# A change to a kernel

A Trainium2 kernel in Tile for eight cores. Each change is traced through the code before it is run; then its result is given, and at the end why.

## The inputs

From the reference program:

~~~python
kernel_name = 'mk_macaron_d1_jaxref_r8_2fffa6'
~~~

The reference program's inputs, by name, type and shape, before any split over the cores:

~~~text
L0_attn_hidden_states: bfloat16 [8, 256, 512]
L0_attn_Wq: bfloat16 [4096, 512]
L0_attn_Wk: bfloat16 [1024, 512]
L0_attn_Wv: bfloat16 [1024, 512]
L0_attn_Wo: bfloat16 [512, 4096]
L0_ffn_router_w: bfloat16 [512, 16]
L0_ffn_router_b: bfloat16 [16]
L0_ffn_router_bias: bfloat16 [16]
L0_ffn_ew1: bfloat16 [16, 512, 128]
L0_ffn_eb1: bfloat16 [16, 128]
L0_ffn_ew2: bfloat16 [16, 512, 128]
L0_ffn_eb2: bfloat16 [16, 128]
L0_ffn_ew3: bfloat16 [16, 128, 512]
L0_ffn_eb3: bfloat16 [16, 512]
L0_ffn_sw1: bfloat16 [512, 256]
L0_ffn_sb1: bfloat16 [256]
L0_ffn_sw2: bfloat16 [512, 256]
L0_ffn_sb2: bfloat16 [256]
L0_ffn_sw3: bfloat16 [256, 512]
L0_ffn_sb3: bfloat16 [512]
~~~

## The kernel

This version passes the check below.

~~~python
import numpy as np
import ml_dtypes
import concourse.tile as tile
import concourse.bass as bass
from concourse import mybir
BF = mybir.dt.bfloat16
F32 = mybir.dt.float32
U32 = mybir.dt.uint32
I32 = mybir.dt.int32
ACTF = mybir.ActivationFunctionType
ALU = mybir.AluOpType
AX = mybir.AxisListType
ET = mybir.EngineType
S, E, H, KV, D = 256, 512, 32, 8, 128
NE, INTER, SI = 16, 128, 256
WARM0, WARM1, WARM2, WARM3 = 44, 4, 28, 5
NS = 5
SCALE = 1.0 / float(np.sqrt(D))
NEG = -1e30
WHY = "an index that max_index found in a row of 16"
WHYN = "a count of 16 flags"
def input_shard_spec():
    return {"L0_attn_hidden_states": (("core_a", "core_b", "hbm"), None, None)}
def kernel(tc, ins, outs):
    nc = tc.nc
    out = outs[0]
    x_in = ins["L0_attn_hidden_states"]
    def I(k):
        h = ins["L0_ffn_" + k]
        return h[tuple(slice(None) for _ in h.shape)]
    Wq, Wk, Wv, Wo = (ins["L0_attn_W" + c] for c in "qkvo")
    inv = 1.0 / (10000.0 ** (np.arange(0, D, 2, dtype=np.float32) / D))
    ang = np.arange(S, dtype=np.float32)[None, :] * inv[:, None]
    ang = np.concatenate([ang, ang], 0)
    sgn = np.concatenate([np.ones((64, 1)), -np.ones((64, 1))], 0)
    tabs = np.stack([np.cos(ang), np.sin(ang) * sgn], 1).astype(ml_dtypes.bfloat16)
    tabs_d = nc.inline_tensor(tabs, name="rope_tabs")
    ii = np.arange(128)
    mA = np.where(ii[None, :] >= ii[:, None], 0.0, NEG)
    mB = np.where(ii[None, :] <= ii[:, None], 0.0, NEG)
    eye = np.eye(128)
    io = np.concatenate([np.tile(np.arange(16)[None], (128, 1)), np.arange(128)[:, None], np.full((128, 1), -0.5)], 1)
    cst = np.concatenate([eye, np.ones((128, 16)), 2 * eye, io, 0.5 * eye, 4 * eye], 1).astype(ml_dtypes.bfloat16)
    cst_d = nc.inline_tensor(cst, name="cst_tab")
    msk = np.concatenate([np.tile(mA, 4), np.tile(mB, 4)], 1).astype(ml_dtypes.bfloat16)
    msk_d = nc.inline_tensor(msk, name="msk_tab")
    with (
        tc.sbuf_pool(name="w", bufs=1) as W,
        tc.sbuf_pool(name="a", bufs=1) as A,
        tc.sbuf_pool(name="t", bufs=2) as T,
        tc.psum_pool(name="ps", bufs=4) as PS,
        tc.psum_pool(name="tp", bufs=2) as PT,
        tc.psum_pool(name="acc", bufs=2) as PA,
    ):
        zero = W.tile([128, 128], BF, name="zero")
        nc.vector.memset(zero[:], 0.0)
        tiny = W.tile([128, 1], F32, name="tiny")
        nc.scalar.activation(tiny[:], zero[:, 0:1], ACTF.Exp)
        x = [A.tile([128, E], BF, name=f"x{t}") for t in range(2)]
        for t in range(2):
            nc.sync.dma_start(x[t][:], x_in[0, t * 128:(t + 1) * 128, :])
        cs = W.tile([128, 546], BF, name="cs")
        nc.sync.dma_start(cs[:], cst_d[:])
        ident, ones, ident2, identh, ident4 = cs[:, 0:128], cs[:, 128:144], cs[:, 144:272], cs[:, 290:418], cs[:, 418:546]
        rw = W.tile([128, 4, NE], BF, name="rw")
        nc.sync.dma_start(rw[:], I("router_w").rearrange("(p c) e -> p c e", c=4))
        rbb = W.tile([128, 2, NE], BF, name="rbb")
        nc.sync.dma_start(rbb[:, 0, :], I("router_b")[None, :].broadcast_to([128, NE]))
        nc.sync.dma_start(rbb[:, 1, :], I("router_bias")[None, :].broadcast_to([128, NE]))
        iot = W.tile([128, 18], F32, name="iot")
        nc.gpsimd.tensor_copy(iot[:], cs[:, 272:290])
        iota, iotap = iot[:, 0:16], iot[0:16, 16:17]
        mhalf_t = W.tile([128, 1], F32, name="mhalf")
        nc.vector.memset(mhalf_t[:], -0.5)
        mhalf = mhalf_t[:]
        sb = W.tile([2, 2, 128], BF, name="sb")
        nc.gpsimd.dma_start(sb[:, 0, :], I("sb1").rearrange("(a b) -> a b", b=128))
        nc.gpsimd.dma_start(sb[:, 1, :], I("sb2").rearrange("(a b) -> a b", b=128))
        sw1 = W.tile([128, 4, SI], BF, name="sw1")
        sw2 = W.tile([128, 4, SI], BF, name="sw2")
        sw3 = W.tile([128, 2, E], BF, name="sw3")
        nc.sync.dma_start(sw1[:], I("sw1").rearrange("(p c) i -> p c i", c=4))
        nc.sync.dma_start(sw2[:], I("sw2").rearrange("(p c) i -> p c i", c=4))
        nc.sync.dma_start(sw3[:], I("sw3").rearrange("(k p) e -> p k e", p=128))
        eb = W.tile([16, 2, 128], BF, name="eb")
        nc.sync.dma_start(eb[:, 0, :], I("eb1"))
        nc.sync.dma_start(eb[:, 1, :], I("eb2"))
        b3 = W.tile([17, E], BF, name="b3")
        nc.sync.dma_start(b3[0:16, :], I("eb3"))
        nc.sync.dma_start(b3[16:17, :], I("sb3")[None, :])
        b3x2 = W.tile([17, E], BF, name="b3x2")
        msk_t = W.tile([128, 1024], BF, name="msk")
        mask = [msk_t[:, 0:512], msk_t[:, 512:1024]]
        tabs_t = W.tile([128, 2, S], BF, name="tabs")
        big = W.tile([128, 3, NE, E], BF, name="big")
        bigf = big[:].rearrange("p a b c -> p (a b c)")
        WvT = bigf[:, 0:4096].rearrange("p (c n) -> p c n", c=4)
        WkT = bigf[:, 4096:8192].rearrange("p (c n) -> p c n", c=4)
        WqT = [bigf[:, 8192 + 2048 * g:8192 + 2048 * (g + 1)].rearrange("p (c n) -> p c n", c=4) for g in range(KV)]
        WoT = W.tile([128, KV, 4, E], BF, name="WoT")
        nc.sync.dma_start_transpose(WvT, Wv[:, :])
        def load_attn_weights():
            nc.sync.dma_start_transpose(WkT, Wk[:, :])
            for g in range(KV + 4):
                if g < KV:
                    nc.sync.dma_start_transpose(WqT[g], Wq[g * 512:(g + 1) * 512, :])
                if g == 0:
                    nc.sync.dma_start(tabs_t[:], tabs_d[:])
                    nc.sync.dma_start(msk_t[:], msk_d[:])
                if g >= 4:
                    nc.sync.dma_start_transpose(WoT[:, g - 4], Wo[:, (g - 4) * 512:(g - 3) * 512])
        def psum(shape, dt, name):
            return PS.tile(shape, dt, name=name, tag="ps")
        def warm(n):
            wp = psum([128, 128], F32, "warm")
            for _ in range(n):
                nc.tensor.matmul(wp[:], lhsT=zero[:], rhs=zero[:], start=True, stop=True)
        warm(WARM0)
        sb_ps = psum([128, 4], F32, "sb_ps")
        for j in range(2):
            nc.tensor.matmul(sb_ps[:, 2 * j:2 * j + 2], lhsT=sb[:, j, :], rhs=ident[0:2, 0:2], start=True, stop=True)
        sbT = W.tile([128, 4], F32, name="sbT")
        nc.vector.tensor_copy(sbT[:], sb_ps[:])
        sbh = W.tile([128, 2], F32, name="sbh")
        nc.vector.tensor_scalar(sbh[:], sb_ps[:, 0:2], 0.5, None, ALU.mult)
        def layernorm_steps(src, strided, dst, eps=1e-5, copy=None):
            st = T.tile([128, 6], F32, name="st")
            nc.vector.bn_stats(st[:], src)
            if copy is not None:
                nc.scalar.copy(copy, src)
                src = copy
            mv = T.tile([128, 2], F32, name="mv")
            nc.vector.bn_aggr(mv[:], st[:])
            ve = T.tile([128, 1], F32, name="ve")
            nc.vector.tensor_scalar(ve[:], mv[:, 1:2], eps, None, ALU.add)
            yield
            rstd = T.tile([128, 1], F32, name="rstd")
            nc.gpsimd.tensor_tensor(rstd[:], ve[:], mhalf, ALU.pow)
            yield
            xn = T.tile([128, E], BF, name="xn")
            nc.vector.tensor_scalar(xn[:], src, mv[:, 0:1], rstd[:], ALU.subtract, ALU.mult)
            yield
            tp = PT.tile([128, 4, 128], BF, name="tpx", tag="tp")
            for c in range(4):
                src_c = xn[:].rearrange("p (q c) -> p c q", c=4)[:, c, :] if strided else xn[:, c * 128:(c + 1) * 128]
                nc.tensor.transpose(tp[:, c, :], src_c, ident)
            yield
            nc.vector.tensor_copy(dst, tp[:])
            yield
        class FFN:
            def __init__(self, srcs, tag, resident, copies=None, steps=False):
                self.steps = self.route(srcs, tag, resident, copies or [None] * len(srcs))
                self.hs = [[] for _ in srcs]
                self.acc = [None] * len(srcs)
                if not steps:
                    for _ in self.steps:
                        pass
            def route(self, srcs, tag, resident, copies):
                self.nt, self.tag, self.resident = nt, _, _ = len(srcs), tag, resident
                self.n = n = 128 * nt
                self.xT = A.tile([128, 4, n], BF, name="xT_" + tag)
                self.gT = A.tile([17, n], BF, name="gT_" + tag)
                lns = [layernorm_steps(srcs[t], True, self.xT[:, :, t * 128:(t + 1) * 128], copy=copies[t]) for t in range(nt)]
                for _ in range(5):
                    for ln in lns:
                        next(ln)
                    yield
                lg = psum([128, nt, NE], F32, "lg")
                for t in range(nt):
                    for c in range(4):
                        nc.tensor.matmul(lg[:, t, :], lhsT=self.xT[:, c, t * 128:(t + 1) * 128], rhs=rw[:, c, :],
                                         start=(c == 0), stop=(c == 3))
                yield "logits"
                l = T.tile([128, nt, NE], F32, name="l" + str(nt))
                nc.vector.tensor_tensor(l[:], lg[:], rbb[:, 0:1, :].broadcast_to([128, nt, NE]), ALU.add)
                nm = T.tile([128, nt], F32, name="nm" + str(nt))
                nc.vector.tensor_reduce(nm[:], l[:], axis=AX.X, op=ALU.max, negate=True)
                yield
                ex = T.tile([128, nt, NE], F32, name="ex" + str(nt))
                sm = T.tile([128, nt], F32, name="sm" + str(nt))
                for t in range(nt):
                    nc.scalar.activation(ex[:, t, :], l[:, t, :], ACTF.Exp, bias=nm[:, t:t + 1], accum_out=sm[:, t:t + 1])
                yield
                rs = T.tile([128, nt], F32, name="rs" + str(nt))
                nc.vector.reciprocal(rs[:], sm[:])
                sc = T.tile([128, nt, NE], F32, name="sc" + str(nt))
                m8 = T.tile([128, nt, 8], F32, name="m8" + str(nt))
                i8 = T.tile([128, nt, 8], U32, name="i8" + str(nt))
                for t in range(nt):
                    nc.vector.scalar_tensor_tensor(sc[:, t, :], ex[:, t, :], rs[:, t:t + 1], rbb[:, 1, :], ALU.mult, ALU.add)
                for t in range(nt):
                    nc.vector.max(m8[:, t, :], sc[:, t, :])
                for t in range(nt):
                    nc.vector.max_index(i8[:, t, :], m8[:, t, :], sc[:, t, :])
                oh = T.tile([128, nt, 2, NE], BF, name="oh" + str(nt))
                nc.vector.tensor_tensor(oh[:], iota[:, None, None, :].broadcast_to([128, nt, 2, NE]),
                                        i8[:, :, 0:2, None].broadcast_to([128, nt, 2, NE]), ALU.is_equal)
                nz = T.tile([128, nt, NE], BF, name="nz" + str(nt))
                nc.vector.tensor_tensor(nz[:], oh[:, :, 0, :], oh[:, :, 1, :], ALU.add)
                yield
                cn = psum([16, NE], F32, "cn")
                for t in range(nt):
                    nc.tensor.matmul(cn[:], lhsT=ones, rhs=nz[:, t, :], start=(t == 0), stop=(t == nt - 1))
                gab = T.tile([128, nt, 2, NE], F32, name="gab" + str(nt))
                nc.vector.tensor_tensor(gab[:], oh[:], m8[:, :, 0:2, None].broadcast_to([128, nt, 2, NE]), ALU.mult)
                gate = T.tile([128, nt, 17], BF, name="gate" + str(nt))
                nc.gpsimd.memset(gate[:, :, 16:17], 1.0)
                nc.vector.tensor_tensor(gate[:, :, 0:16], gab[:, :, 0, :], gab[:, :, 1, :], ALU.add)
                yield "counted"
                key = T.tile([16, NE], F32, name="key")
                nc.vector.scalar_tensor_tensor(key[:], cn[:], 32.0, iota[0:16, :], ALU.mult, ALU.add)
                self.ixlo = A.tile([16, 8], U32, name="ixlo_" + tag)
                self.idx = idx = A.tile([16, 16], U32, name="idx_" + tag)
                k8 = T.tile([16, 8], F32, name="k8")
                nc.vector.max(k8[:], key[:])
                nc.vector.max_index(self.ixlo[:], k8[:], key[:])
                self.regs = {}
                key2 = T.tile([16, NE], F32, name="key2")
                nc.vector.match_replace(key2[:], k8[:], key[:], -1.0)
                self.nf = T.tile([16, NE], F32, name="nf")
                nact = T.tile([16, 1], F32, name="nact")
                nc.vector.tensor_scalar(self.nf[:], key[:], 31.5, 0.0, ALU.is_gt, ALU.add, accum_out=nact[:])
                k8b = T.tile([16, 8], F32, name="k8b")
                nc.vector.max(k8b[:], key2[:])
                self.ni = A.tile([16, 1], I32, name="ni_" + tag)
                nc.vector.tensor_copy(self.ni[:], nact[:])
                nc.vector.max_index(idx[:, 8:16], k8b[:], key2[:])
                nc.vector.tensor_copy(idx[:, 0:8], self.ixlo[:])
                self.P = A.tile([16, 16], BF, name="P_" + tag)
                nc.vector.tensor_scalar(self.P[:], idx[:], iotap, None, ALU.is_equal)
                yield "ranked"
                gps = PT.tile([17, n], BF, name="gps", tag="tp")
                for t in range(nt):
                    nc.tensor.transpose(gps[:, t * 128:(t + 1) * 128], gate[:, t, :], ident)
                self.G = A.tile([128, NE, n], BF, name="G_" + tag, tag={"f1": "qT", "f20": "G", "f21": "kT"}[tag])
                yield
                bps = psum([128, 2, 16], F32, "bps")
                for j in range(2):
                    nc.tensor.matmul(bps[:, j, :], lhsT=eb[:, j, :], rhs=self.P[:], start=True, stop=True)
                nc.vector.tensor_copy(self.gT[:], gps[:])
                yield
                self.bT = A.tile([128, 2, 16], F32, name="bT_" + tag)
                nc.vector.tensor_copy(self.bT[:], bps[:])
                self.bh = A.tile([128, 16], F32, name="bh_" + tag)
                nc.vector.tensor_scalar(self.bh[:], bps[:, 0, :], 0.5, None, ALU.mult)
                self.w = {}
            def load_regs(self, s0, n):
                _, vals = nc.values_load_multi_w_load_instructions(
                    (self.ixlo if s0 + n <= 8 else self.idx)[0:1, s0:s0 + n], engines=[ET.PE] if self.resident else [ET.SP], min_val=0,
                    max_val=NE - 1, skip_runtime_bounds_check_because=WHY)
                for j, v in enumerate(vals):
                    self.regs[s0 + j] = v
                    if self.resident:
                        self.w[s0 + j] = [big[:, k, bass.ds(v, 1), :].rearrange("p o i -> p (o i)") for k in range(3)]
            def load(self, s, e=None):
                e = self.regs[s] if e is None else e
                w = W.tile([128, 3, E], BF, name=f"slot{s}_{self.tag}", tag=f"sl{s}")
                for j, nm in enumerate(("ew1", "ew2")):
                    nc.sync.dma_start(w[:, j, :].rearrange("p (c i) -> p c i", c=4),
                                  I(nm)[bass.ds(e, 1)].rearrange("o (p c) i -> p (o c) i", c=4))
                self.last_load = nc.sync.dma_start(w[:, 2, :], I("ew3")[bass.ds(e, 1)].rearrange("o p e -> p (o e)"))
                self.w[s] = [w[:, k, :] for k in range(3)]
            def gates(self, s0, ns):
                n = self.n
                per = 512 // n
                for s in range(s0, s0 + ns, per):
                    per = min(per, s0 + ns - s)
                    gp = psum([128, per, n], F32, "gp")
                    for j in range(per):
                        nc.tensor.matmul(gp[:, j, :], lhsT=self.P[:, s + j:s + j + 1].broadcast_to([16, 128]),
                                         rhs=self.gT[0:16, :], start=True, stop=True)
                    nc.scalar.copy(self.G[:, s:s + per, :], gp[:])
            def hidden(self, ts, w1, w2, bh, b1, b2, w3, g):
                lo, n = ts[0] * 128, 128 * len(ts)
                hp = psum([128, 2, n], F32, "hp")
                for j, w in enumerate((w1, w2)):
                    for c in range(4):
                        nc.tensor.matmul(hp[:, j, :], lhsT=w(c), rhs=self.xT[:, c, lo:lo + n],
                                         start=(c == 0), stop=(c == 3))
                if not self.resident:
                    s1 = T.tile([128, n], BF, name="s1", bufs=2)
                    nc.scalar.activation(s1[:], hp[:, 0, :], ACTF.Silu, bias=b1)
                    return ts, hp, s1, None, b2, w3, g
                za = T.tile([128, n], F32, name="za", bufs=3)
                nc.scalar.activation(za[:], hp[:, 0, :], ACTF.Identity, bias=b1)
                if g is not None:
                    gz = T.tile([128, n], F32, name="gz", bufs=3)
                    nc.gpsimd.tensor_tensor(gz[:], za[:], g, ALU.mult)
                    za = gz
                th = T.tile([128, n], F32, name="th", bufs=3)
                nc.scalar.activation(th[:], hp[:, 0, :], ACTF.Tanh, bias=bh, scale=0.5)
                return ts, hp, za, th, b2, w3, None
            def hidden_fin(self, unit):
                ts, hp, ag, th, b2, w3, g = unit
                n = 128 * len(ts)
                if th is not None:
                    zz = T.tile([128, n], F32, name="zz", bufs=2)
                    nc.vector.scalar_tensor_tensor(zz[:], th[:], 1.0, ag[:], ALU.add, ALU.mult)
                    ag = zz
                hh = T.tile([128, n], BF, name="hh", tag="hh" if g is not None else "hhs", bufs=4)
                nc.vector.scalar_tensor_tensor(hh[:], hp[:, 1, :], b2, ag[:], ALU.add, ALU.mult)
                if g is not None:
                    hg = T.tile([128, n], BF, name="hg", bufs=5)
                    nc.vector.tensor_tensor(hg[:], hh[:], g, ALU.mult)
                    hh = hg
                for j, t in enumerate(ts):
                    self.hs[t].append((hh[:, j * 128:(j + 1) * 128], w3))
            def down(self, t, stop=False):
                for k, (hh, w3) in enumerate(self.hs[t]):
                    nc.tensor.matmul(self.acc[t][:], lhsT=hh, rhs=w3, start=False,
                                     stop=stop and k == len(self.hs[t]) - 1)
                self.hs[t] = []
            def shared(self, ts, k):
                for t in ts:
                    if self.acc[t] is None:
                        self.acc[t] = PA.tile([128, E], F32, name="facc", tag="acc")
                return self.hidden(ts, lambda c: sw1[:, c, k * 128:(k + 1) * 128], lambda c: sw2[:, c, k * 128:(k + 1) * 128],
                                   sbh[:, k:k + 1], sbT[:, k:k + 1], sbT[:, 2 + k:3 + k], sw3[:, k, :], None)
            def slot(self, ts, s):
                w = self.w[s]
                return self.hidden(ts, lambda c: w[0][:, c * 128:(c + 1) * 128], lambda c: w[1][:, c * 128:(c + 1) * 128],
                                   self.bh[:, s:s + 1], self.bT[:, 0, s:s + 1], self.bT[:, 1, s:s + 1], w[2],
                                   self.G[:, s, ts[0] * 128:(ts[-1] + 1) * 128])
            def any_slot(self, i):
                Ps = T.tile([16, 1], BF, name="Ps")
                nc.vector.tensor_copy(Ps[:], self.P[:, bass.ds(i, 1)])
                bs = T.tile([128, 3], F32, name="bs")
                for j in range(2):
                    nc.vector.tensor_copy(bs[:, j:j + 1], self.bT[:, j, bass.ds(i, 1)])
                nc.vector.tensor_copy(bs[:, 2:3], self.bh[:, bass.ds(i, 1)])
                ix = T.tile([1, 1], U32, name="ix")
                nc.vector.tensor_copy(ix[:], self.idx[0:1, bass.ds(i, 1)])
                e = nc.values_load(ix[0:1, 0:1], engines=[ET.PE] if self.resident else [ET.SP], min_val=0,
                                   max_val=NE - 1, skip_runtime_bounds_check_because=WHY)
                if self.resident:
                    w = [big[:, k, bass.ds(e, 1), :].rearrange("p o i -> p (o i)") for k in range(3)]
                else:
                    self.load("x", e)
                    w = self.w["x"]
                n = self.n
                gp = psum([128, n], F32, "gp")
                nc.tensor.matmul(gp[:], lhsT=Ps[:].broadcast_to([16, 128]), rhs=self.gT[0:16, :], start=True, stop=True)
                g = T.tile([128, n], BF, name="g1")
                nc.scalar.copy(g[:], gp[:])
                ts = list(range(self.nt))
                self.hidden_fin(self.hidden(
                    ts, lambda c: w[0][:, c * 128:(c + 1) * 128], lambda c: w[1][:, c * 128:(c + 1) * 128],
                    bs[:, 2:3], bs[:, 0:1], bs[:, 1:2], w[2], g[:]))
                for t in ts:
                    self.down(t)
            def bias3(self, t, stop=False):
                nc.tensor.matmul(self.acc[t][:], lhsT=self.gT[:, t * 128:(t + 1) * 128], rhs=(b3x2 if self.resident else b3)[:],
                                 start=False, stop=stop)
        x2 = [A.tile([128, E], BF, name=f"x2_{t}") for t in range(2)]
        def rest(fs, ni):
            n_act = nc.values_load(ni[0:1, 0:1], min_val=0, max_val=NE, skip_runtime_bounds_check_because=WHYN)
            with tc.If(n_act > NS):
                for f in fs:
                    held, f.hs = f.hs, [[] for _ in f.hs]
                    if f.resident:
                        f.load_regs(NS, 2)
                    f.gates(NS, 2)
                    for s in range(NS, NS + 2):
                        f.hidden_fin(f.slot(list(range(f.nt)), s))
                        for t in range(f.nt):
                            f.down(t)
                    f.hs = held
                with tc.If(n_act > NS + 2):
                    with tc.For_i(NS + 2, n_act, 1) as i:
                        for f in fs:
                            held, f.hs = f.hs, [[] for _ in f.hs]
                            f.any_slot(i)
                            f.hs = held
        f1 = FFN([x[0][:], x[1][:]], "f1", False, steps=True)
        def f1_route():
            for mark in f1.steps:
                if mark == "logits":
                    with tc.high_priority(-300):
                        sh0 = f1.shared([0, 1], 0)
                        warm(14)
                if mark == "counted":
                    with tc.high_priority(-300):
                        sh1 = f1.shared([0, 1], 1)
                        warm(4)
                if mark == "ranked":
                    f1.hidden_fin(sh0)
            f1.hidden_fin(sh1)
            for t in range(2):
                nc.tensor.matmul(f1.acc[t][:], lhsT=ident2, rhs=x[t][:], start=True, stop=False)
        with tc.manual_schedule(engines={ET.PE}):
            f1_route()
        f1.load_regs(0, NS + 2)
        for s in range(NS + 2):
            f1.load(s)
        with tc.issue_after(f1.last_load.ins):
            load_attn_weights()
        rest([f1], f1.ni)
        xaT = A.tile([128, 4, S], BF, name="xaT")
        with tc.manual_schedule(engines={ET.PE, ET.DVE}):
            f1.gates(0, NS)
            for t in range(2):
                f1.down(t)
                f1.bias3(t)
            units = []
            for s in range(NS):
                if s < 3:
                    warm(WARM1)
                units.append(f1.slot([0, 1], s))
                if s > 0:
                    for t in range(2):
                        f1.down(t)
                    f1.hidden_fin(units[s - 1])
            f1.hidden_fin(units[-1])
            warm(8)
            lns = []
            for t in range(2):
                f1.down(t, stop=True)
                lns.append(layernorm_steps(f1.acc[t][:], False, xaT[:, :, t * 128:(t + 1) * 128], 4e-5, x2[t][:]))
            for k in range(3):
                for ln in lns:
                    next(ln)
            warm(WARM2)
            for ln in lns:
                for _ in ln:
                    pass
        v = A.tile([128, 2, KV * D], BF, name="v")
        for t in range(2):
            for n in range(2):
                pv = psum([128, 512], F32, "pv")
                for c in range(4):
                    nc.tensor.matmul(pv[:], lhsT=xaT[:, c, t * 128:(t + 1) * 128], rhs=WvT[:, c, n * 512:(n + 1) * 512],
                                     start=(c == 0), stop=(c == 3))
                nc.scalar.copy(v[:, t, n * 512:(n + 1) * 512], pv[:])
        cosb = tabs_t[:, 0:1, :].broadcast_to([128, 2, S])
        sinb = tabs_t[:, 1:2, :].broadcast_to([128, 2, S])
        def proj_rope(w, dst, scale, split=1, add_eng=nc.gpsimd):
            pq = psum([128, 2, S], F32, "pq")
            n = S if split == 1 else 128
            for t in range(split):
                for j in range(2):
                    for c in range(4):
                        nc.tensor.matmul(pq[:, j, t * n:(t + 1) * n], lhsT=w[:, c, j * 128:(j + 1) * 128],
                                         rhs=xaT[:, c, t * n:(t + 1) * n], start=(c == 0), stop=(c == 3))
            raw = T.tile([128, 2, S], BF, name="raw", bufs=5)
            nc.scalar.activation(raw[:], pq[:], ACTF.Copy, scale=scale)
            yield
            qc = T.tile([128, 2, S], BF, name="qc", bufs=3)
            nc.vector.tensor_tensor(qc[:], raw[:], cosb, ALU.mult)
            qs = T.tile([128, 2, S], BF, name="qs", bufs=3)
            nc.vector.tensor_tensor(qs[0:64], raw[64:128], sinb[64:128], ALU.mult)
            nc.vector.tensor_tensor(qs[64:128], raw[0:64], sinb[0:64], ALU.mult)
            add_eng.tensor_tensor(dst, qc[:], qs[:], ALU.add)
        kT = A.tile([128, KV, S], BF, name="kT")
        qT = A.tile([128, H, S], BF, name="qT")
        oacc = {}
        x3 = [A.tile([128, E], BF, name=f"x3_{t}") for t in range(2)]
        def k_proj(j, **kw):
            return proj_rope(WkT[:, :, j * 256:(j + 1) * 256], kT[:, 2 * j:2 * j + 2, :], 1.0, 2, **kw)
        def q_proj(g, j, **kw):
            return proj_rope(WqT[g][:, :, j * 256:(j + 1) * 256], qT[:, g * 4 + 2 * j:g * 4 + 2 * j + 2, :], SCALE, **kw)
        def all_of(*gens):
            for gen in gens:
                for _ in gen:
                    pass
        seq = [(g, 0) for g in range(KV)] + [(g, 1) for g in range(KV)]
        N = len(seq)
        sps, nms, prs, pns, pts, ats = {}, {}, {}, {}, {}, {}
        def scores(i):
            g, b = seq[i]
            qs_, ks_ = b * 128, (1 - b) * 128
            sps[i] = sp = psum([128, 4, 128], F32, "sp")
            nc.tensor.matmul(sp[:].rearrange("p h q -> p (h q)"), lhsT=ident, rhs=mask[b], start=True, stop=True)
            for h in range(4):
                nc.tensor.matmul(sp[:, h, :], lhsT=qT[:, g * 4 + h, qs_:qs_ + 128], rhs=kT[:, g, ks_:ks_ + 128],
                                 start=False, stop=True, skip_group_check=True)
        def rowmax(i):
            nms[i] = nmx = T.tile([128, 4], F32, name="nmx", bufs=4)
            nc.vector.tensor_reduce(nmx[:], sps[i][:], axis=AX.X, op=ALU.max, negate=True)
        def expo(i):
            sp = sps.pop(i)
            nmx = nms.pop(i)
            p = T.tile([128, 4, 128], BF, name="p", bufs=3)
            sums = T.tile([128, 4], F32, name="sums", bufs=4)
            for h in range(4):
                nc.scalar.activation(p[:, h, :], sp[:, h, :], ACTF.Exp, bias=nmx[:, h:h + 1],
                                     accum_out=sums[:, h:h + 1])
            prs[i] = p, sums
        def norm(i):
            p, sums = prs.pop(i)
            rec = T.tile([128, 4], F32, name="rec", bufs=4)
            nc.vector.reciprocal(rec[:], sums[:])
            pns[i] = pn = T.tile([128, 4, 128], BF, name="pn", bufs=3)
            for h in (3, 0, 1, 2):
                (nc.gpsimd if seq[i][1] == 1 and h == 3 else nc.vector).tensor_scalar(pn[:, h, :], p[:, h, :], rec[:, h:h + 1], None, ALU.mult)
        def transp(i):
            pn = pns.pop(i)
            pT_ps = PT.tile([128, 4, 128], BF, name="pT_ps", tag="tp")
            for h in (0, 1, 2, 3):
                nc.tensor.transpose(pT_ps[:, h, :], pn[:, h, :], ident)
            pts[i] = pT = T.tile([128, 512], BF, name="pT", bufs=3)
            nc.scalar.copy(pT[:], pT_ps[:].rearrange("p h q -> p (h q)"))
        def av(i):
            g, b = seq[i]
            ps = PT.tile([128, 4, 128], F32, name="av", tag="tp")
            nc.tensor.matmul(ps[:].rearrange("p h q -> p (h q)"), lhsT=v[:, 1 - b, g * 128:(g + 1) * 128], rhs=pts.pop(i)[:],
                             start=True, stop=True)
            ats[i] = aT = T.tile([128, 4, 128], BF, name="aT", bufs=4)
            if b == 0:
                nc.scalar.copy(aT[:], ps[:])
            else:
                nc.vector.tensor_copy(aT[:], ps[:])
        def wo(i):
            g, b = seq[i]
            aT = ats.pop(i)
            if g == 0:
                oacc[b] = PA.tile([128, E], F32, name="oacc", tag="acc")
                nc.tensor.matmul(oacc[b][:], lhsT=identh, rhs=x2[b][:], start=True, stop=False)
            for h in range(4):
                nc.tensor.matmul(oacc[b][:], lhsT=aT[:, h, :], rhs=WoT[:, g, h, :],
                                 start=False, stop=(g == KV - 1 and h == 3))
        def experts(k):
            nm = ("ew1", "ew2", "ew3")[k]
            for e0 in range(0, NE, 4):
                if k < 2:
                    nc.sync.dma_start(big[:, k, e0:e0 + 4, :].rearrange("p e (c i) -> p e c i", c=4),
                                      I(nm)[e0:e0 + 4].rearrange("e (p c) i -> p e c i", c=4))
                else:
                    nc.sync.dma_start(big[:, k, e0:e0 + 4, :], I(nm)[e0:e0 + 4].rearrange("e p n -> p e n"))
        all_of(k_proj(0, add_eng=nc.vector), q_proj(0, 0, add_eng=nc.vector), q_proj(0, 1), q_proj(1, 0), q_proj(1, 1), q_proj(2, 0), q_proj(2, 1))
        f2 = []
        old = []
        units = []
        def route_step(i):
            if f2:
                next(f2[0].steps, None)
        def unit(k):
            units.append(f2[0].shared([0], k) if k < 2 else f2[0].slot([0], k - 2))
        def fin(k):
            f2[0].hidden_fin(units[k])
        def ffn_jobs(i):
            f20 = f2[0]
            if i == N + 1:
                unit(0)
            if i == N + 2:
                nc.tensor.matmul(f20.acc[0][:], lhsT=ident4, rhs=x3[0][:], start=True, stop=False)
                fin(0)
                unit(1)
            if i == N + 3:
                all_of(f20.steps)
                f20.load_regs(0, NS)
                f20.gates(0, NS)
                fin(1)
                f20.down(0)
                unit(2)
        with tc.manual_schedule(engines={ET.PE, ET.Activation, ET.DVE, ET.Pool}):
            for i in range(N + 5):
                gens = []
                if 0 <= i < 3:
                    gens.append(k_proj(i + 1))
                if i + 3 < KV:
                    gens += [q_proj(i + 3, 0), q_proj(i + 3, 1)]
                if i < N:
                    scores(i)
                    rowmax(i)
                    expo(i)
                if 0 <= i - 1 < N:
                    norm(i - 1)
                all_of(*old)
                for gen in gens[:1]:
                    next(gen)
                route_step(i)
                if 0 <= i - 5 < N:
                    wo(i - 5)
                if 0 <= i - 2 < N:
                    transp(i - 2)
                route_step(i)
                for gen in gens[1:]:
                    next(gen)
                old = gens
                if 0 <= i - 3 < N:
                    av(i - 3)
                route_step(i)
                if i == KV:
                    nc.vector.tensor_scalar(b3x2[:], b3[:], 2.0, None, ALU.mult)
                if i == KV + 4:
                    f2.append(FFN([oacc[0][:]], "f20", True, [x3[0][:]], steps=True))
                if i > N:
                    ffn_jobs(i)
                if i in (2, 3, 7):
                    experts((2, 3, 7).index(i))
            f20, f21 = f2[0], FFN([oacc[1][:]], "f21", True, [x3[1][:]], steps=True)
            f2.append(f21)
            def chain():
                next(f21.steps, None)
            chain()
            f20.down(0)
            unit(3)
            chain()
            fin(2)
            unit(4)
            chain()
            f20.down(0)
            fin(3)
            warm(WARM3)
            chain()
            chain()
            unit(5)
            f20.down(0)
            chain()
            fin(4)
            unit(6)
            chain()
            f20.down(0)
            chain()
            fin(5)
            v0 = f21.shared([0], 0)
            nc.tensor.matmul(f21.acc[0][:], lhsT=ident4, rhs=x3[1][:], start=True, stop=False)
            f20.down(0)
            chain()
            chain()
            fin(6)
            v1 = f21.shared([0], 1)
            f20.down(0)
            warm(WARM3)
            chain()
            chain()
            chain()
            chain()
            f21.hidden_fin(v0)
            f21.hidden_fin(v1)
            f21.gates(0, NS)
            f21.down(0)
            all_of(f21.steps)
            f21.bias3(0)
            warm(WARM3)
        mine = [A.tile([128, E], BF, name=f"mine{t}") for t in range(2)]
        every = [WoT[:, 2 * t:2 * t + 2].rearrange("p g h e -> p (g h) e") for t in range(2)]
        nimax = A.tile([16, 1], I32, name="nimax")
        nc.vector.tensor_tensor(nimax[:], f2[0].ni[:], f2[1].ni[:], ALU.max)
        rest(f2, nimax)
        with tc.collective(replica_groups=[list(range(8))], shared_outs=every, sems=2) as cc:
            def send(t):
                cc.remote_dma_broadcast_einops(every[t], mine[t][:], remote_sem=cc.sems[t], repeat="R p f -> S p R f")
            def store(t):
                nc.sync.dma_start(out[:, t * 128:(t + 1) * 128, :].rearrange("r p e -> p r e"), every[t])
            with tc.manual_schedule(engines={ET.PE, ET.Activation, ET.DVE}):
                f21.load_regs(0, NS)
                f20.bias3(0, True)
                nc.scalar.activation(mine[0][:], f20.acc[0][:], ACTF.Copy, scale=0.25)
                send(0)
                units = []
                for s in range(NS):
                    units.append(f21.slot([0], s))
                    f21.down(0)
                    if s > 0:
                        f21.hidden_fin(units[s - 1])
                f21.hidden_fin(units[-1])
                f21.down(0, stop=True)
                nc.scalar.activation(mine[1][:], f21.acc[0][:], ACTF.Copy, scale=0.25)
            send(1)
            cc.wait_inc(cc.sems[0], 16, acquire=[every[0]])
            store(0)
            cc.wait_inc(cc.sems[1], 16, acquire=[every[1]])
            store(1)
~~~

## The check

Each version is built for the chip and then run in the instruction-level simulator with its race detector on. The run must end, and the outputs must be finite and agree with the reference within bounds. A version can fail by a data race, a semaphore race, a deadlock, NaN or inf, wrong values, a read of memory that it has not written, or a refusal by the build. The simulator fills memory that was never written with NaN and refuses most reads of bytes that still belong to an earlier tile. Tile gives a tile its slot at its first write; tiles of one tag take their slots in the order in which the code first writes them, while other ready work may be reordered; a deadlock over slots is found when the kernel is built.

## Change 1, to the kernel above

~~~diff
--- before.py
+++ after.py
@@ -13,7 +13,7 @@
 ET = mybir.EngineType
 S, E, H, KV, D = 256, 512, 32, 8, 128
 NE, INTER, SI = 16, 128, 256
-WARM0, WARM1, WARM2, WARM3 = 44, 4, 28, 5
+WARM0, WARM1, WARM2, WARM3 = 40, 4, 26, 5
 NS = 5
 SCALE = 1.0 / float(np.sqrt(D))
 NEG = -1e30
@@ -116,19 +116,22 @@
             for _ in range(n):
                 nc.tensor.matmul(wp[:], lhsT=zero[:], rhs=zero[:], start=True, stop=True)
         warm(WARM0)
-        sb_ps = psum([128, 4], F32, "sb_ps")
-        for j in range(2):
-            nc.tensor.matmul(sb_ps[:, 2 * j:2 * j + 2], lhsT=sb[:, j, :], rhs=ident[0:2, 0:2], start=True, stop=True)
         sbT = W.tile([128, 4], F32, name="sbT")
-        nc.vector.tensor_copy(sbT[:], sb_ps[:])
         sbh = W.tile([128, 2], F32, name="sbh")
-        nc.vector.tensor_scalar(sbh[:], sb_ps[:, 0:2], 0.5, None, ALU.mult)
-        def layernorm_steps(src, strided, dst, eps=1e-5, copy=None):
+        def shared_bias():
+            sb_ps = psum([128, 4], F32, "sb_ps")
+            for j in range(2):
+                nc.tensor.matmul(sb_ps[:, 2 * j:2 * j + 2], lhsT=sb[:, j, :], rhs=ident[0:2, 0:2], start=True, stop=True)
+            nc.vector.tensor_copy(sbT[:], sb_ps[:])
+            nc.vector.tensor_scalar(sbh[:], sb_ps[:, 0:2], 0.5, None, ALU.mult)
+        def layernorm_steps(src, strided, dst, eps=1e-5, copy=None, on_act=False):
             st = T.tile([128, 6], F32, name="st")
             nc.vector.bn_stats(st[:], src)
             if copy is not None:
                 nc.scalar.copy(copy, src)
                 src = copy
+            if on_act:
+                yield
             mv = T.tile([128, 2], F32, name="mv")
             nc.vector.bn_aggr(mv[:], st[:])
             ve = T.tile([128, 1], F32, name="ve")
@@ -145,7 +148,7 @@
                 src_c = xn[:].rearrange("p (q c) -> p c q", c=4)[:, c, :] if strided else xn[:, c * 128:(c + 1) * 128]
                 nc.tensor.transpose(tp[:, c, :], src_c, ident)
             yield
-            nc.vector.tensor_copy(dst, tp[:])
+            (nc.scalar.copy if on_act else nc.vector.tensor_copy)(dst, tp[:])
             yield
         class FFN:
             def __init__(self, srcs, tag, resident, copies=None, steps=False):
@@ -175,7 +178,7 @@
                 nc.vector.tensor_tensor(l[:], lg[:], rbb[:, 0:1, :].broadcast_to([128, nt, NE]), ALU.add)
                 nm = T.tile([128, nt], F32, name="nm" + str(nt))
                 nc.vector.tensor_reduce(nm[:], l[:], axis=AX.X, op=ALU.max, negate=True)
-                yield
+                yield "maxed"
                 ex = T.tile([128, nt, NE], F32, name="ex" + str(nt))
                 sm = T.tile([128, nt], F32, name="sm" + str(nt))
                 for t in range(nt):
@@ -294,11 +297,13 @@
                 ts, hp, ag, th, b2, w3, g = unit
                 n = 128 * len(ts)
                 if th is not None:
-                    zz = T.tile([128, n], F32, name="zz", bufs=2)
-                    nc.vector.scalar_tensor_tensor(zz[:], th[:], 1.0, ag[:], ALU.add, ALU.mult)
-                    ag = zz
+                    u = T.tile([128, n], F32, name="zz", bufs=2)
+                    nc.vector.scalar_tensor_tensor(u[:], hp[:, 1, :], b2, ag[:], ALU.add, ALU.mult)
                 hh = T.tile([128, n], BF, name="hh", tag="hh" if g is not None else "hhs", bufs=4)
-                nc.vector.scalar_tensor_tensor(hh[:], hp[:, 1, :], b2, ag[:], ALU.add, ALU.mult)
+                if th is not None:
+                    nc.vector.scalar_tensor_tensor(hh[:], th[:], 1.0, u[:], ALU.add, ALU.mult)
+                else:
+                    nc.vector.scalar_tensor_tensor(hh[:], hp[:, 1, :], b2, ag[:], ALU.add, ALU.mult)
                 if g is not None:
                     hg = T.tile([128, n], BF, name="hg", bufs=5)
                     nc.vector.tensor_tensor(hg[:], hh[:], g, ALU.mult)
@@ -373,21 +378,21 @@
                             f.hs = held
         f1 = FFN([x[0][:], x[1][:]], "f1", False, steps=True)
         def f1_route():
-            for mark in f1.steps:
+            for k, mark in enumerate(f1.steps):
+                if k == 2:
+                    shared_bias()
                 if mark == "logits":
-                    with tc.high_priority(-300):
-                        sh0 = f1.shared([0, 1], 0)
-                        warm(14)
+                    sh0 = f1.shared([0, 1], 0)
+                    warm(14)
                 if mark == "counted":
-                    with tc.high_priority(-300):
-                        sh1 = f1.shared([0, 1], 1)
-                        warm(4)
+                    sh1 = f1.shared([0, 1], 1)
+                    warm(4)
                 if mark == "ranked":
                     f1.hidden_fin(sh0)
             f1.hidden_fin(sh1)
             for t in range(2):
                 nc.tensor.matmul(f1.acc[t][:], lhsT=ident2, rhs=x[t][:], start=True, stop=False)
-        with tc.manual_schedule(engines={ET.PE}):
+        with tc.manual_schedule(engines={ET.PE, ET.DVE}):
             f1_route()
         f1.load_regs(0, NS + 2)
         for s in range(NS + 2):
@@ -403,26 +408,34 @@
                 f1.bias3(t)
             units = []
             for s in range(NS):
-                if s < 3:
+                if s < 1:
                     warm(WARM1)
                 units.append(f1.slot([0, 1], s))
                 if s > 0:
                     for t in range(2):
                         f1.down(t)
                     f1.hidden_fin(units[s - 1])
+            for t in range(2):
+                f1.down(t)
             f1.hidden_fin(units[-1])
             warm(8)
-            lns = []
             for t in range(2):
                 f1.down(t, stop=True)
-                lns.append(layernorm_steps(f1.acc[t][:], False, xaT[:, :, t * 128:(t + 1) * 128], 4e-5, x2[t][:]))
-            for k in range(3):
-                for ln in lns:
-                    next(ln)
+            ln0, ln1 = (layernorm_steps(f1.acc[t][:], False, xaT[:, :, t * 128:(t + 1) * 128], 4e-5, x2[t][:], True)
+                        for t in range(2))
+            next(ln0)
+            next(ln0)
+            next(ln0)
+            next(ln1)
+            next(ln0)
+            next(ln1)
+            next(ln1)
             warm(WARM2)
-            for ln in lns:
-                for _ in ln:
-                    pass
+            next(ln0)
+            next(ln0)
+            next(ln1)
+            next(ln1)
+            next(ln1)
         v = A.tile([128, 2, KV * D], BF, name="v")
         for t in range(2):
             for n in range(2):
@@ -530,8 +543,12 @@
         f2 = []
         old = []
         units = []
-        def route_step(i):
-            if f2:
+        route_at = {(KV + 4, 1), (KV + 4, 2), (KV + 5, 0), (KV + 5, 1), (KV + 5, 2), (KV + 6, 0), (KV + 6, 1),
+                    (KV + 6, 2), (KV + 7, 1), (KV + 8, 0), (KV + 8, 1), (KV + 9, 0), (KV + 9, 1), (KV + 9, 2)}
+        def route_step(i, j):
+            if (i, j) == (KV + 4, 1):
+                f2.append(FFN([oacc[0][:]], "f20", True, [x3[0][:]], steps=True))
+            if (i, j) in route_at:
                 next(f2[0].steps, None)
         def unit(k):
             units.append(f2[0].shared([0], k) if k < 2 else f2[0].slot([0], k - 2))
@@ -539,21 +556,15 @@
             f2[0].hidden_fin(units[k])
         def ffn_jobs(i):
             f20 = f2[0]
-            if i == N + 1:
-                unit(0)
             if i == N + 2:
-                nc.tensor.matmul(f20.acc[0][:], lhsT=ident4, rhs=x3[0][:], start=True, stop=False)
-                fin(0)
-                unit(1)
-            if i == N + 3:
+                wo(N - 2)
                 all_of(f20.steps)
                 f20.load_regs(0, NS)
                 f20.gates(0, NS)
-                fin(1)
-                f20.down(0)
-                unit(2)
+                unit(0)
+                wo(N - 1)
         with tc.manual_schedule(engines={ET.PE, ET.Activation, ET.DVE, ET.Pool}):
-            for i in range(N + 5):
+            for i in range(N + 3):
                 gens = []
                 if 0 <= i < 3:
                     gens.append(k_proj(i + 1))
@@ -568,22 +579,20 @@
                 all_of(*old)
                 for gen in gens[:1]:
                     next(gen)
-                route_step(i)
+                route_step(i, 0)
                 if 0 <= i - 5 < N:
                     wo(i - 5)
                 if 0 <= i - 2 < N:
                     transp(i - 2)
-                route_step(i)
+                route_step(i, 1)
                 for gen in gens[1:]:
                     next(gen)
                 old = gens
                 if 0 <= i - 3 < N:
                     av(i - 3)
-                route_step(i)
+                route_step(i, 2)
                 if i == KV:
                     nc.vector.tensor_scalar(b3x2[:], b3[:], 2.0, None, ALU.mult)
-                if i == KV + 4:
-                    f2.append(FFN([oacc[0][:]], "f20", True, [x3[0][:]], steps=True))
                 if i > N:
                     ffn_jobs(i)
                 if i in (2, 3, 7):
@@ -593,46 +602,50 @@
             def chain():
                 next(f21.steps, None)
             chain()
+            chain()
+            nc.tensor.matmul(f20.acc[0][:], lhsT=ident4, rhs=x3[0][:], start=True, stop=False)
+            unit(1)
+            fin(0)
+            unit(2)
+            chain()
+            fin(1)
             f20.down(0)
             unit(3)
             chain()
+            chain()
+            f20.down(0)
             fin(2)
+            chain()
+            chain()
+            chain()
             unit(4)
-            chain()
             f20.down(0)
             fin(3)
-            warm(WARM3)
-            chain()
-            chain()
             unit(5)
             f20.down(0)
             chain()
+            v0 = f21.shared([0], 0)
+            nc.tensor.matmul(f21.acc[0][:], lhsT=ident4, rhs=x3[1][:], start=True, stop=False)
+            chain()
             fin(4)
             unit(6)
             chain()
             f20.down(0)
-            chain()
+            v1 = f21.shared([0], 1)
             fin(5)
-            v0 = f21.shared([0], 0)
-            nc.tensor.matmul(f21.acc[0][:], lhsT=ident4, rhs=x3[1][:], start=True, stop=False)
+            chain()
+            chain()
+            f21.hidden_fin(v0)
+            chain()
             f20.down(0)
-            chain()
-            chain()
             fin(6)
-            v1 = f21.shared([0], 1)
-            f20.down(0)
-            warm(WARM3)
-            chain()
-            chain()
-            chain()
-            chain()
-            f21.hidden_fin(v0)
             f21.hidden_fin(v1)
             f21.gates(0, NS)
             f21.down(0)
+            f20.down(0)
             all_of(f21.steps)
             f21.bias3(0)
-            warm(WARM3)
+            f21.down(0)
         mine = [A.tile([128, E], BF, name=f"mine{t}") for t in range(2)]
         every = [WoT[:, 2 * t:2 * t + 2].rearrange("p g h e -> p (g h) e") for t in range(2)]
         nimax = A.tile([16, 1], I32, name="nimax")
~~~

### Trace

1. The hunks, in order.
 - WARM0 and WARM2 shrink.
 - `sb_ps` and its two DVE reads move into `shared_bias()` (PSUM tag `ps`).
 - `layernorm_steps` gains `on_act`: one extra yield, and the last copy goes to ScalarE.
 - The mark "maxed" is named.
 - `hidden_fin` multiplies in another order, through `u` (tag `zz`).
 - `f1_route` calls `shared_bias` at k == 2, drops `high_priority`, and adds DVE to the manual order.
 - The f1 slot loop has fewer warms and an extra `down`; ln0/ln1 are interleaved by hand.
 - The attention loop ends at N+3, with `route_at` placing the f20 steps; `wo(14)` and `wo(15)` move into `ffn_jobs`.
 - The tail of f20 units and f21 chains is reordered (tags `ps`, `tp`, `acc`, `th`, `za`, `gz`, `hhs`).

2. `sbT` and `sbh`: is either read before its write? `shared_bias()` runs at k == 2, after the third step (xn). The first reader is `f1.shared([0, 1], 0)` at "logits", the sixth yield (k = 5). `sb` and `cs` are DMA-loaded above. Written first, under the same names.

3. The f1 `ps` slots, four of them. At "logits": `lg`, hp0 and a warm tile that nobody reads. At "counted": hp0, `cn`, hp1, warm, four in all, and `lg` was freed by the read into `l`. `bps` comes after `hidden_fin(sh0)`, and `cn` was read by `key`. Could the new DVE order form a cycle with PE? DVE runs key through P, then `hidden_fin(sh0)`, which needs the Silu of sh0, whose matmuls PE issued at "logits". PE's `bps` needs P, earlier on DVE. Every dependence points backwards in code order.

4. `hidden_fin`: is the arithmetic kept? Before: ((th+1)·ag), then (hp1+b2)·that. Now u = (hp1+b2)·ag and hh = (th+1)·u. The product is the same, with u in fp32. Operands: u takes one PSUM tensor, `hp[:, 1, :]`, and SBUF `ag`; hh takes two SBUF tensors starting at partition 0. The Trainium skill allows a VectorE instruction one PSUM tensor input, so this is legal. The non-resident branch keeps the old line.

5. The f1 slot loop. s=0: slot 0. s=1: slot 1, `down` emits the shared products only if still queued (they were emitted before the loop), fin 0. s=4: slot 4, down emits fin 2, fin 3. The new `down` emits fin 3; then fin 4; then `down(t, stop=True)` has exactly unit 4's product, so the stop flag is emitted on a real matmul. `s1` with two buffers holds units s-1 and s, as the loop needs.

6. ln0/ln1 with `on_act=True` have six yields: stats, ve, rstd, xn, transposes, copy. ln0 is called 3 + 1 + 2 = 6 times. ln1 is called 1 + 2 + 3 = 6 times. Both reach `(nc.scalar.copy ...)(dst, tp[:])`, so both halves of `xaT` are written before `pv` reads them. ScalarE may read bf16 PSUM at element alignment by the Trainium skill's PSUM page, and the destination is SBUF.

7. f20 steps: `route` calls `next(ln)` five times, and with `on_act` False there are five yields. Afterwards: logits 6, maxed 7, ex 8, oh/nz 9, counted 10, ranked 11, gps 12, bps 13, bT end 14. `route_at` has 14 pairs: two at i=12, three at 13, three at 14, one at 15, two at 16, three at 17. So step 14 lands on (17, 2), before `ffn_jobs(18)` calls `load_regs`, `gates` and `unit(0)`. `self.w = {}` is also set before `load_regs` fills it.

8. Is `oacc[0]` complete at (12, 1)? In that iteration `wo(i - 5)` is wo(7), g = 7 with b = 0, its last, and it stands before `route_step(i, 1)`. Closed by that position.

9. The end of the loop: i reaches 18. norm(15) at 16, transp(15) at 17, av(15) at 18, wo(13) at 18, then `wo(N - 2)` and `wo(N - 1)` in the job. av(14) ran at 17. All sixteen wo's are issued once, before f21 reads `oacc[1]`. aT holds at most three live tiles out of four.

10. `tp`, two slots. (13,1) writes tpx; av(10) takes the other after transp(11)'s ScalarE copy; (13,2) reads tpx. At 17: gps at (17,0), pT_ps of transp(15), then the gT copy at (17,1), then av(14). Never three live at once, and each release stands earlier.

11. `acc`, two slots. f20's facc is named in `unit(0)` but first written by the `ident4` matmul after two chains; `oacc[0]` was last read at (12,1). f21's facc is first written after v0, and `oacc[1]`'s readers are in chain 1. The start=True matmul precedes each first `down` with content: f20's after fin(1), f21's after the gates.

12. The tail, chains numbered: 1, 2, ident4, u1, fin0, u2, 3, fin1, down, u3, 4, 5, down (empty), fin2, 6, 7, 8, u4, down, fin3, u5, down, 9, v0, ident4, 10, fin4, u6, 11, down, v1, fin5, 12, 13, fin v0, 14, down, fin6, fin v1, gates, downs. Fourteen chains; f21's `gates` follows gT (13) and P (11), and v0 follows xT (5). Units 0 to 6 are each finished and emitted once; the last `f20.down(0)` takes fin6.

13. Are there enough `ps` slots? At chain 10: hp4, hp5, v0, cn, four. u6 needs hp4 freed: fin4 is before it. v1 needs `cn` freed: chain 11's `key` is before it. Then hp5, v0, hp6, v1. `bps` in chain 13 needs hp5: fin5 is before it.

14. `th` has three buffers. At v1 the live ones are u5, v0 and u6, so v1's Tanh needs a fourth, and the releasing fin(5) is written after v1. Is that a cycle? fin(5) runs on DVE, behind chain 11, which needs only cn. Its operands are hp5, th5 and gz5, all produced before v1. ScalarE stalls at v1's Tanh, and nothing that fin(5) needs is queued on ScalarE behind it. PE's v1 matmuls use the freed cn slot. DVE reaches fin(5), frees th5, and Tanh proceeds. A stall, not a cycle. `za`: v0 and v1 live, the others freed by Pool. `gz`: u4 freed by fin4 before u6. `hhs`: at most three or four live, with releasing downs issued earlier on PE.

15. After the block: `rest` saves empty `hs`; f20 ends by `bias3(0, True)`, f21 by its slots. The final `f21.down(0)` is empty and emits nothing. The dropped warm tiles had no readers.

16. Weighing: counts, generator lengths and slot demands all close. The riskiest new access is v1's fourth `th` tile, closed by `fin(5)` depending only on earlier work. The forecast is a pass, with a remaining doubt about how the builder treats that out-of-order release.

Verdict before the run: it passes the check (chance of passing: 85 in 100).

### Result

The version passed the check.

## Why change 1 passed

A near version read memory that it had not written, or went out of bounds:

~~~text
concourse.bass_interp.WorkerFailure: Worker process crashed during simulation: 1 (exit code 1), 2 (exit code 1), 3 (exit code 1), 4 (exit code 1), 5 (exit code 1), 6 (exit code 1), 7 (exit code 1), 8 (exit code 1)
Worker 1 raised RuntimeError: Attempt to read data for sbuf tensor sbT_193 (id: 26) accessed memory that's uninitialized
(The other workers' errors are in this exception's `raised`, and on stderr.)
~~~

From that version to this one:

~~~diff
--- before.py
+++ after.py
@@ -379,5 +379,7 @@
         f1 = FFN([x[0][:], x[1][:]], "f1", False, steps=True)
         def f1_route():
-            for mark in f1.steps:
+            for k, mark in enumerate(f1.steps):
+                if k == 2:
+                    shared_bias()
                 if mark == "logits":
                     sh0 = f1.shared([0, 1], 0)
@@ -388,6 +390,4 @@
                 if mark == "ranked":
                     f1.hidden_fin(sh0)
-                if mark == "maxed":
-                    shared_bias()
             f1.hidden_fin(sh1)
             for t in range(2):
@@ -544,11 +544,10 @@
         old = []
         units = []
-        route_at = {(KV + 4, 0): 1, (KV + 4, 1): 1, (KV + 4, 2): 1, (KV + 5, 0): 1, (KV + 5, 1): 1, (KV + 5, 2): 1,
-                    (KV + 6, 0): 1, (KV + 6, 1): 1, (KV + 7, 0): 1, (KV + 7, 2): 1, (KV + 8, 0): 1, (KV + 8, 2): 1,
-                    (KV + 9, 0): 1, (KV + 9, 1): 1}
+        route_at = {(KV + 4, 1), (KV + 4, 2), (KV + 5, 0), (KV + 5, 1), (KV + 5, 2), (KV + 6, 0), (KV + 6, 1),
+                    (KV + 6, 2), (KV + 7, 1), (KV + 8, 0), (KV + 8, 1), (KV + 9, 0), (KV + 9, 1), (KV + 9, 2)}
         def route_step(i, j):
-            if i == KV + 4 and j == 0:
+            if (i, j) == (KV + 4, 1):
                 f2.append(FFN([oacc[0][:]], "f20", True, [x3[0][:]], steps=True))
-            for _ in range(route_at.get((i, j), 0)):
+            if (i, j) in route_at:
                 next(f2[0].steps, None)
         def unit(k):
~~~

The place most easily broken is the deferred write of `sbT`. The change wraps that write in `shared_bias()`, while `f1.shared([0, 1], 0)` at "logits" passes `sbT[:, k:k+1]` as the Silu bias. The line `if k == 2: shared_bias()` emits the write three yields before "logits", which is k = 5.

The near version called `shared_bias()` at "maxed", the yield after "logits". The Silu therefore stood before any write of `sbT`. Its message names exactly that tensor: a read of `sbT_193` "accessed memory that's uninitialized". The rule comes from the message and the check: memory that was never written may not be read as an activation's bias, as `sbT` is here.

The differing lines hold a second guard. The near version built f20 at `i == KV + 4 and j == 0` and took its first step there, before `wo(i - 5)` emits wo(7), the last accumulation into `oacc[0]`. By the code it would have normalised an incomplete sum. This is not run, since the near version stopped earlier. Now `(i, j) == (KV + 4, 1)` stands after that `wo`.

The tightest slot is v1's fourth `th` with `bufs=3`. The tile to be freed is unit 5's, and `fin(5)` on DVE needs only earlier work.

On a chip. No chip run of this version is shown, and a pass in the simulator leaves that open.

The trace in hindsight. The forecast was right. Step 2 decided the risk that the near version shows, by placing `shared_bias()` at k = 2 before "logits" at k = 5. Step 8 closed the other guard through the position of wo(7). 

Recounted: 14 entries in `route_at`, 14 `chain()` calls, six advances each for ln0 and ln1, and four `ps` tiles at chain 10. In step 14 the live `th` tiles before v1 are those of u5, v0 and u6, so v1 is indeed the fourth.

The pass settles step 16's doubt about a release written after the tile that waits for it: this order builds and runs in the simulator. No step rested on a left-out line.

To carry over. When a setup write becomes a function called from a generator's marks, count the yields and check that the call precedes the first reader's mark; likewise, a consumer moved between steps must stay after the last accumulating matmul.
